# A change to a kernel

A Trainium2 kernel in raw Bass. Each change is traced through the code before it is run; then its result is given, and at the end why.

## The inputs

From the reference program:

~~~python
kernel_name = 'mk_adaln_d1_jaxref_r8_c929d4'
~~~

The reference program's inputs, by name, type and shape:

~~~text
L0_attn_x: float32 [16, 256, 128]
L0_attn_ln1_w: float32 [128]
L0_attn_Wq: float32 [128, 128]
L0_attn_Wk: float32 [128, 128]
L0_attn_Wv: float32 [128, 128]
L0_attn_rel_bias: float32 [32, 16]
L0_attn_scale: float32 [16]
L0_attn_Wo: float32 [128, 128]
L0_attn_ln2_w: float32 [128]
L0_attn_W1: float32 [128, 512]
L0_attn_W2: float32 [512, 128]
L0_ffn_gate_w: float32 [32, 128]
L0_ffn_w1: float32 [32, 128, 96]
L0_ffn_w3: float32 [32, 128, 96]
L0_ffn_w2: float32 [32, 96, 128]
L0_ffn_e_bias: float32 [32]
L0_c: float32 [16, 128]
L0_wmod: float32 [128, 768]
~~~

## The kernel

This version passes the check below. Parts that the changes do not touch are left out, as marked.

~~~python
from contextlib import ExitStack
import numpy as np
import concourse.bass as bass
from concourse import mybir
ALU = mybir.AluOpType
ACT = mybir.ActivationFunctionType
F32 = mybir.dt.float32
BF16 = mybir.dt.bfloat16
I32 = mybir.dt.int32
U32 = mybir.dt.uint32
AX_X = mybir.AxisListType.X
RMAX = bass.bass_isa.ReduceOp.max
P = 128
NB, SEQ, D = 16, 256, 128
TPB = SEQ // P
NT = NB * TPB
H, HD = 16, 8
HID = 512
NBUCKET, MAXDIST = 32, 128
NE, TOPK, INNER = 32, 4, 96
LN_EPS, RMS_EPS, KQ_EPS = 1e-5, 1e-6, 1e-6
MASKED = -1e30
SAFE = 80.0
RL = 3 * P
UNITS = H // 2
HW = SEQ + P
UW = 2 * HW
QH = 4
DW = 144
YROWS = NT * P * TOPK
REGION = NB * SEQ + P
DUMMY = NE * REGION
XTILES = NT * TOPK + NE
XG = 4
SLOTS = 64
LIVES = YROWS // (SLOTS * P)
YGROUP = 4
XSTEPS = XTILES // XG
GROUP = 4
NPAIR = NB // 2
S_A, S_B = 0, 2
PRE, CTX = 4, 6
def bucket_one_hot():
    out = np.zeros((NBUCKET, RL), np.float32)
    exact = NBUCKET // 2
    for d in range(1, SEQ):
        if d < exact:
            n = d
        else:
            big = np.log(np.float32(d) / np.float32(exact)) / np.float32(np.log(MAXDIST / exact))
            n = min(exact + int(np.float32(big * np.float32(NBUCKET - exact))), NBUCKET - 1)
        out[n, d + P - 1] = 1.0
    return out
def build(nc, x, ln1_w, Wq, Wk, Wv, rel_bias, scale, Wo, ln2_w, W1, W2, gate_w, w1, w3, w2, e_bias, c, wmod,
          onehot, out):
    ctx = ExitStack()
    with ctx:
        def sb(name, shape, dt=F32):
            return ctx.enter_context(nc.sbuf_tensor(name, shape, dt))
        def sem(name):
            return ctx.enter_context(nc.semaphore(name))
        def dram(name, shape):
            return nc.dram_tensor(name, shape, F32, kind="Internal").ap()
# ... lines 64 to 68 left out
        ident = sb("ident", [P, P])
# ... lines 70 to 97 left out
        X = sb("X", [P, NT, D])
        YQ = sb("YQ", [P, NT * D + GROUP * TPB * TOPK * DW])
        Y = YQ[:, 0:NT * D].rearrange("p (n d) -> p n d", d=D)
        BIAS = sb("BIAS", [P, UNITS, UW])
# ... lines 102 to 110 left out
        XH = sb("XH", [P, TPB, D])
        hT = [sb(f"hT{i}", [P, SEQ]) for i in range(2)]
        HB = [sb(f"HB{i}", [P, TPB, D]) for i in range(2)]
        ssq = [sb(f"ssq{i}", [P, TPB]) for i in range(2)]
        hsq = sb("hsq", [P, TPB, D])
        QKN = sb("QKN", [P, 2 * TPB * P])
        QKR = sb("QKR", [P, 2 * TPB * P])
        sq = QKR
        RAW = [sb(f"RAW{i}", [P, TPB, 3 * D]) for i in range(2)]
        head_of = sb("head_of", [P, H])
        hmask = sb("hmask", [P, QH])
        QKT = YQ[:, NT * D:]
        QM = [QKT[:, i * (QH + 1) * SEQ:i * (QH + 1) * SEQ + QH * SEQ].rearrange("p (j t) -> p j t", j=QH)
              for i in range(2)]
        KT = [QKT[:, i * (QH + 1) * SEQ + QH * SEQ:(i + 1) * (QH + 1) * SEQ] for i in range(2)]
        V = [sb(f"V{i}", [P, TPB, H, 32]) for i in range(2)]
        NARG = 2 * TPB * H + TPB
# ... lines 128 to 132 left out
        L = [sb(f"L{i}", [P, UW]) for i in range(2)]
        LM = sb("LM", [P, UW])
        PR = [sb(f"PR{i}", [P, UW]) for i in range(4)]
        YT = sb("YT", [P, H // 4, SEQ])
        rden = sb("rden", [P, TPB, H])
        YN = sb("YN", [P, TPB, D])
        YNT = sb("YNT", [P, SEQ])
        raw_flat = [RAW[i][:, :, :].rearrange("p t d -> p (t d)") for i in range(2)]
        mT = [raw_flat[i][:, 0:SEQ] for i in range(2)]
        YS = [raw_flat[i][:, SEQ:SEQ + TPB * D].rearrange("p (t d) -> p t d", t=TPB) for i in range(2)]
# ... lines 143 to 150 left out
        ROWS = [f.rearrange("p (t k w) -> p t k w", t=TPB, k=TOPK) for f in h2_flat]
# ... lines 152 to 158 left out
        OH = [sb(f"OH{i}", [P, TPB, TOPK, NE], BF16) for i in range(2)]
        OHT = sb("OHT", [P, TPB, TOPK, NE])
# ... lines 161 to 198 left out
        G = [f[:, i * TPB * TOPK * D:(i + 1) * TPB * TOPK * D].rearrange("p (t k d) -> p t k d", t=TPB, k=TOPK)
# ... lines 200 to 202 left out
        def summed_on_pe(b):
            return b % 3 != 2
        PS = ctx.enter_context(nc.psum_tensor("PS", [P, 8, 512], F32))
# ... lines 206 to 221 left out
        def at(b, *batches):
            return isinstance(b, int) and b in batches
        def bank(b, n=512, m=0):
            return PS[:, b, m:m + n]
        def pair_of(b, n):
            return [(b, n), (b + 1, n + 1)]
        def all_turns(eng, turn, entered=False):
            pairs = [pair_of(2 * k, 2 * (k % 2)) for k in range(NPAIR)]
            def pair(k):
                return pairs[k] if 0 <= k < NPAIR else []
            def one(k):
                turn(pair(k), pair(k - 1), pair(k - 2) if k > 2 else [], pair(k + 1), k, (k - 1) // 2)
            for k in range(3 if entered else 2, NPAIR + 2):
                one(k)
        def settle(eng):
            eng.sem_inc(s["settled"], 1)
        class Steps:
            def __init__(self, eng, name, start=0, alone=False):
                self.eng, self.sem, self.n, self.at, self.alone = eng, s[name], start, 0, alone
            def __call__(self, ins):
                ins.then_inc(self.sem, 1)
                self.n += 1
                return ins
            def wait(self):
                self.eng.wait_ge(self.sem, self.at + self.n)
                if self.alone:
                    settle(self.eng)
# ... lines 249 to 265 left out
        def mean_var(dve, step, r, mean=mean, var=var, tmp=rstd, st1=st1, st2=st2):
            step.wait()
            step(dve.tensor_tensor(st1[:, r], stats[:, r, 1], stats[:, r, 4], ALU.add))
            step(dve.tensor_tensor(st2[:, r], stats[:, r, 1], stats[:, r, 4], ALU.subtract))
            step(dve.tensor_tensor(tmp[:, r], stats[:, r, 2], stats[:, r, 5], ALU.add))
            step.wait()
            step(dve.tensor_scalar(mean[:, r], st1[:, r], 0.5, None, ALU.mult))
            step(dve.scalar_tensor_tensor(st2[:, r], st2[:, r], 0.25, st2[:, r], ALU.mult, ALU.mult))
            step.wait()
            step(dve.scalar_tensor_tensor(var[:, r], tmp[:, r], 1.0 / D, st2[:, r], ALU.mult, ALU.add))
        def load_many(engine, table, at, top, n=8):
            return nc.values_load_multi_w_load_instructions(
                table[:, bass.ds(at, n)], engines=[engine], min_val=0, max_val=top,
                skip_runtime_bounds_check_because="every entry is clamped where the table is made")[1]
        def row_stats(dve, step, src):
            for n in range(NT):
                last = dve.bn_stats(stats[:, n, :], src[:, n, :])
            step(last)
        def tok(buf, b, t=0, n=1):
            return buf[:, bass.ds(b * TPB + t, n), :]
        def tok1(buf, b, t):
            return tok(buf, b, t).rearrange("p a d -> p (a d)")
        @block.sync
        def _(sp):
# ... lines 290 to 304 left out
            def rows_of_mod(first, n):
                return bass.AP(mod_rows.tensor, first * 6 * D, [[0, P], [6 * D, n], [1, 2 * D]])
            sp.dma_start(moda[:, 0:4, :, :].rearrange("p b m d -> p b (m d)"), rows_of_mod(0, 4)).then_inc(s["ld_moda0"], 16)
            sp.wait_ge(s["wr_dist"], 16)
            def replicate(j):
                sp.dma_start(dist_rep[j::QH, :, :].rearrange("h p l -> p h l"),
                             bass.AP(dist_row.tensor, j * RL, [[0, P], [QH * RL, QH], [1, RL]])
                             ).then_inc(s[f"rep_dist{j}"], 16)
            def skew(j):
                sp.wait_ge(s[f"rep_dist{j}"], 16)
                heads = BIAS[:, 2 * j:2 * j + 2, :].rearrange("p u (i w) -> p (u i) w", w=HW)
                for first, w in ((0, SEQ), (SEQ, P)):
                    src = bass.AP(dist_rep.tensor, j * P * RL + P, [[RL - 1, P], [QH * P * RL, QH], [1, w]])
                    sp.dma_start(heads[:, :, first:first + w], src).then_inc(s[f"ld_bias{j}"], 16)
            replicate(0)
# ... lines 320 to 327 left out
            skew(3)
            for dst, src in (*((wo[g * QH * HD:(g + 1) * QH * HD, :], Wo.rearrange("(c g d) n -> g c d n", c=QH, g=QH)[g])
                               for g in range(QH)),
                             (w1s[:, :], W1), (w2s[:, :, :], W2.rearrange("(c p) d -> p c d", p=P)),
                             (ln2[:, :], ln2_w.rearrange("(p a) -> p a", a=1)),
                             (ebias[:, :], e_bias.rearrange("(a e) -> a e", a=1).to_broadcast([P, NE])),
                             (w2e[:, :, :], w2.rearrange("e i d -> i e d"))):
                sp.dma_start(dst, src).then_inc(s["ld_v"], 16)
            sp.wait_ge(s["zero_ready"], 1)
            sp.dma_start(bass.AP(xs.tensor, NB * SEQ * DW, [[DW, P], [REGION * DW, NE], [1, DW]]),
                         pad_row[:, :].unsqueeze(1).to_broadcast([P, NE, DW])).then_inc(s["zero_done"], 16)
            sp.dma_start(xs[DUMMY:DUMMY + P, :], pad_row[:, :]).then_inc(s["zero_done"], 16)
            sp.wait_ge(s["h_ready"], NB)
# ... lines 341 to 353 left out
            def rows_at(i):
                return load_many(mybir.EngineType.SP, rows_of, i * XG, DUMMY)
            def load_pair(rows, buf):
                for j in range(2 * XG):
                    sp.dma_start(xg[buf + j // XG][:, j % XG, :],
                                 xs[bass.ds(rows[j], P), :]).then_inc(s[f"x_rows{buf + j // XG}"], 16)
# ... lines 360 to 381 left out
        def _(pool):
            st = Steps(pool, "pool_s")
            st(pool.memset(ident[:, :], 0.0))
            st(pool.memset(identb[:, :], 0.0))
            st(pool.memset(tri[:, :], 1.0))
            st(pool.memset(rest[:, :], 1.0))
            st.wait()
            for m in (ident, identb):
                last = pool.affine_select(out=m[:, :], in_=m[:, :], compare_op=ALU.not_equal, fill=1.0, base=0,
                                          pattern=[[-1, P]], channel_multiplier=1)
# ... lines 392 to 419 left out
            STEPS_N = 15
            def scale_h(b, par):
                pool.wait_ge(s["xh_ready"], b + 1)
                settle(pool)
                pool.tensor_tensor(HB[par][:, :, :], XH[:, :, :], moda[:, bass.ds(b, 1), 1, :].to_broadcast([P, TPB, D]),
                                   ALU.mult).then_inc(s["h_scaled"], 1)
            def shift_h(b, par):
                pool.wait_ge(s["h_scaled"], b + 1)
                settle(pool)
                pool.tensor_tensor(HB[par][:, :, :], HB[par][:, :, :],
                                   moda[:, bass.ds(b, 1), 0, :].to_broadcast([P, TPB, D]), ALU.add).then_inc(s["h_ready"], 1)
            def keep_h(b, par):
                pool.wait_ge(s["h_ready"], b + 1)
                settle(pool)
                pool.tensor_copy(tok(Y, b, 0, TPB), HB[par][:, :, :]).then_inc(s["h_kept"], 1)
            def h_rows(b, par):
                if b >= 2:
                    pool.wait_ge(s["hT_ready"], b - 1)
                    settle(pool)
                scale_h(b, par)
                shift_h(b, par)
                keep_h(b, par)
            def squares(b, par):
                pool.wait_ge(s["raw_done"], b + 1)
                settle(pool)
                qk = RAW[par][:, :, 0:2 * D].rearrange("p t (q d) -> p t q d", q=2)
                pool.tensor_tensor(sq[:, :].rearrange("p (q t d) -> p t q d", q=2, t=TPB), qk, qk,
                                   ALU.mult).then_inc(s["sq_done"], 1)
            def norms(b, hb=None, par=None):
# ... lines 449 to 454 left out
                step(pool.tensor_tensor(arg[:, 0:nqk].rearrange("p (q t h) -> p q t h", q=2, t=TPB),
                                        nt1[:, 0:nqk].rearrange("p (q t h) -> p q t h", q=2, t=TPB),
                                        em[:, :].unsqueeze(1).unsqueeze(3).to_broadcast([P, 2, TPB, H]), ALU.add))
                step.wait()
                step(pool.tensor_scalar(rs[:, :].bitcast(I32), arg[:, :].bitcast(I32), -0.5, float(0x5f3759df),
# ... lines 460 to 478 left out
            def values(b, par):
                pool.wait_ge(s["rs_done"], b + 1)
                if not at(b, 0):
                    pool.wait_ge(s["pv_done"], (b - 1) * 4 + 2)
                settle(pool)
                for t in range(TPB):
                    last = pool.tensor_scalar(V[par][:, t, :, 0:HD].rearrange("p (g c) d -> p c g d", c=QH),
                                              RAW[par][:, t, 2 * D:3 * D].rearrange("p (c g d) -> p c g d", c=QH, g=QH),
                                              rs[:, nqk + t:nqk + t + 1], None, ALU.mult)
                last.then_inc(s["v_ready"], 1)
            def row_max(b, units):
                with pool.If(big == 1):
                    for u in units:
                        pool.wait_ge(s["g_in"], b * UNITS + u + 1)
                        settle(pool)
                        pool.partition_all_reduce(LM[:, :], L[u % 2][:, :], P, RMAX).then_inc(s["g_max"], 1)
            def sequence(b, par, left=NB):
                row_max(b, range(0, 2))
                if left >= 1:
                    values(b + 1, 1 - par)
                row_max(b, range(2, 4))
                if left >= 2:
                    squares(b + 2, par)
                    if left >= 4:
                        pool.wait_ge(s["hT_ready"], b + 3)
                        settle(pool)
                        norms(b + 2, b + 4, par)
                    else:
                        norms(b + 2)
                row_max(b, range(4, UNITS))
            pool.wait_ge(s["ld_moda0"], 16)
            settle(pool)
            h_rows(0, 0)
            h_rows(1, 1)
            squares(0, 0)
            h_rows(2, 0)
            values(0, 0)
            squares(1, 1)
            pool.wait_ge(s["hT_ready"], 2)
            settle(pool)
            norms(1, 3, 1)
# ... lines 520 to 530 left out
            def scatter(g):
                for j in range(GROUP):
                    b = g * GROUP + j
                    pool.wait_ge(s["pos_ready"], b + 1)
                    pool.wait_ge(s["h2_copies"], b + 1)
                    settle(pool)
                    for t in range(TPB):
                        for k in range(TOPK):
                            pool.indirect_dma_start(
                                out=xs, out_offset=bass.IndirectOffsetOnAxis(
                                    ap=posi[j][:, t * TOPK + k:t * TOPK + k + 1], axis=0),
                                in_=ROWS[j][:, t, k, :], in_offset=None).then_inc(s[f"scat{j}"], 16)
# ... lines 543 to 562 left out
        def _(act):
            xv = x.rearrange("b (t p) d -> p (b t) d", p=P)
            act.dma_start(X[:, 0:8, :], xv[:, 0:8, :]).then_inc(s["ld_x0"], 16)
            act.sem_inc(s["exp_done"], 2)
            act.wait_ge(s["ld_c"], 16)
            act.activation(cth[:, :], csb[:, :], ACT.Tanh, scale=0.5).then_inc(s["sc_act"], 1)
            for i in range(1, 4):
                act.dma_start(X[:, i * 8:(i + 1) * 8, :], xv[:, i * 8:(i + 1) * 8, :]).then_inc(s["ld_x"], 16)
            def make_hT(b, par):
                act.wait_ge(s["xt_done"], b + 1)
                if not at(b, 0, 1):
                    act.wait_ge(s["qkv_done"], b - 1)
                act.activation(hT[par][:, :], bank(CTX, SEQ), ACT.Copy)
                for t in range(TPB):
                    last = act.activation(hsq[:, t, :], HB[par][:, t, :], ACT.Square, accum_out=ssq[par][:, t:t + 1])
                last.then_inc(s["hT_ready"], 1)
            def raw(b, par):
                act.wait_ge(s["qkv_done"], b + 1)
                act.activation(RAW[par][:, :, :], PS[:, PRE:PRE + TPB, 0:3 * D], ACT.Copy).then_inc(s["raw_done"], 1)
            def qk_heads(b, par):
                act.wait_ge(s["qkt_done"], 2 * b + 1)
                act.activation(KT[par], bank(PRE, SEQ, SEQ), ACT.Copy)
                for j in range(2):
                    last = act.activation(QM[par][:, j, 0:SEQ - 1], bank(PRE, SEQ - 1, 1), ACT.Identity,
                                          scale=hmask[:, j:j + 1])
                last.then_inc(s["qkt_act"], 1)
            def x_hat(b):
                act.wait_ge(s["h_scaled"], b)
                for t in range(TPB):
                    last = act.activation(XH[:, t, :], tok1(X, b, t), ACT.Identity,
                                          bias=nmr[:, bass.ds(b * TPB + t, 1)], scale=rstd[:, bass.ds(b * TPB + t, 1)])
                last.then_inc(s["xh_ready"], 1)
            def exp(b, u):
                act.wait_ge(s["l_ready"], b * UNITS + u + 1 + 2)
                if u % 2 == 0:
                    act.wait_ge(s["pv_done"], b * 4 + u // 2 + 1)
                act.activation(PR[u % 4][:, :], L[u % 2][:, :], ACT.Exp).then_inc(s["exp_done"], 1)
            def context(b, half):
                act.wait_ge(s["pv_done"], b * 4 + 2 * half + 2 + 2)
                if half == 0 and not at(b, 0):
                    act.wait_ge(s["o2_done"], b)
                v = bank(CTX + half).rearrange("p (g t) -> p g t", t=SEQ)
                act.activation(YT[:, 2 * half:2 * half + 2, 1:SEQ], v[:, :, 0:SEQ - 1], ACT.Copy)
                act.activation(YT[:, 2 * half:2 * half + 2, 0:1], v[:, :, SEQ - 1:SEQ], ACT.Copy
                               ).then_inc(s["yt_ready"], 1)
            def yn_T(b):
                act.wait_ge(s["o4_done"], b + 1)
                act.activation(YNT[:, :], bank(CTX + 1, SEQ), ACT.Copy).then_inc(s["ynt_ready"], 1)
            def stage(b, n):
                act.wait_ge(s["y_ready"], b + 1)
                if not at(b, 0, 1):
                    act.wait_ge(s["m_t"], b - 1)
                act.activation(YS[n % 2], tok(Y, b, 0, TPB), ACT.Copy).then_inc(s["ys_staged"], 1)
            def sequence(b, par, first=False, left=NB):
                exp(b, 0)
                exp(b, 1)
                if not first:
                    context(b - 1, 1)
                if left == 0:
                    act.wait_ge(s["v_ready"], NB)
                    act.wait_ge(s["qn_done"], NB)
                    stage(0, 0)
                    stage(1, 1)
                if left >= 2:
                    raw(b + 2, par)
                exp(b, 2)
                exp(b, 3)
                if left >= 1:
                    qk_heads(b + 1, 1 - par)
                exp(b, 4)
                exp(b, 5)
                context(b, 0)
                if not first:
                    yn_T(b - 1)
                exp(b, 6)
                if left >= 3:
                    make_hT(b + 3, 1 - par)
                exp(b, 7)
                if left >= 5:
                    x_hat(b + 5)
            make_hT(0, 0)
            raw(0, 0)
            make_hT(1, 1)
            raw(1, 1)
            act.wait_ge(s["ss_ready"], 1)
# ... lines 648 to 658 left out
            def m_evac(b, n):
                act.wait_ge(s["m_t"], b + 1)
                act.activation(mT[n % 2], bank(0, SEQ), ACT.Copy).then_inc(s["m_tev"], 1)
            def relu(b, n):
                act.wait_ge(s["m_hid"], b + 1)
                act.activation(hid[n % 2][:, :, :].rearrange("p (a c) t -> p a (c t)", a=2), PS[:, 1:3, :],
                               ACT.Relu).then_inc(s["relu_act"], 1)
            def normal(b, n, k, used):
                act.wait_ge(s["ln_ready"], k + 1)
                if not at(b, 0, 1, 2, 3):
                    act.wait_ge(s[f"scat{n}"], used * (16 * TPB * TOPK))
                for t in range(TPB):
                    c_ = (n % 2) * TPB + t
                    last = act.activation(H2[n][:, t, :], tok1(X, b, t), ACT.Identity, bias=nmr_g[:, c_:c_ + 1],
                                          scale=rstd_g[:, c_:c_ + 1])
                last.then_inc(s["xn_ready"], 1)
            def routed(b, n):
                act.wait_ge(s["r_t"], b + 1)
                act.activation(H2T[n % 2], bank(4, SEQ), ACT.Copy).then_inc(s["r_tev"], 1)
                act.wait_ge(s["r_lg"], b + 1)
                act.activation(th[n % 2][:, :, :].rearrange("p t e -> p (t e)"), bank(5, TPB * NE),
                               ACT.Tanh, scale=0.5).then_inc(s["r_th"], 1)
            def copies(b, n):
                act.activation(ROWS[n][:, :, 1:TOPK, 0:D], H2[n].unsqueeze(2).to_broadcast([P, TPB, TOPK - 1, D]),
                               ACT.Copy)
                act.activation(ROWS[n][:, :, :, D + 1], place_no[:, bass.ds(b * TPB * TOPK, TPB * TOPK)]
                               .rearrange("p (t k) -> p t k", t=TPB), ACT.Copy).then_inc(s["h2_copies"], 1)
            def turn(products, rows, places, nxt, k, used):
                for i, batch in enumerate(products):
                    m_evac(*batch)
                    if i > 0 and not places:
                        for row in rows:
                            normal(*row, k, used)
                    relu(*batch)
                if places or not products:
                    for batch in rows:
                        normal(*batch, k, used)
# ... lines 696 to 701 left out
            m_evac(0, 0)
            context(NB - 1, 1)
            relu(0, 0)
            yn_T(NB - 1)
# ... lines 706 to 722 left out
            def silu(i, par):
                act.wait_ge(s["gu_pe"], i + 1)
                act.wait_ge(s["a_dve"], i + 1)
                act.activation(sg[par].rearrange("p (a b i) -> p a b i", a=2, b=2),
                               PS[:, 2 + 2 * par:4 + 2 * par, 0:4 * INNER]
                               .rearrange("p a (b g i) -> p a b g i", b=2, g=2)[:, :, :, 0, :],
                               ACT.Silu).then_inc(s["sg_act"], 1)
            def a_T(i, par):
                act.wait_ge(s["at_pe"], i + 1)
                act.wait_ge(s["y_pe"], i + 1)
                act.activation(aT[par][0:INNER, :], PS[0:INNER, 2 + 2 * par, :], ACT.Copy).then_inc(s["at_act"], 1)
            act.sem_inc(s["at_act"], 2)
            def rows_ev(i, par):
                act.wait_ge(s["xt_pe"], i + 1)
                act.activation(xgT[par], bank(par), ACT.Copy).then_inc(s["xg_ev"], 1)
            def clear(n):
                if n < SLOTS // XG * LIVES:
# ... lines 740 to 743 left out
                    if n >= SLOTS // XG and m % 16 == 0:
                        act.wait_ge(s[f"yst{m // 16}"], 16 * 16)
                    act.activation(YQ[:, m * D:(m + XG) * D], zero[:, :].to_broadcast([P, XG * D]), ACT.Copy)
                    act.activation(yidx[:, m:m + XG].bitcast(F32), zero[:, :].to_broadcast([P, XG]), ACT.Copy
                                   ).then_inc(s["yz"], 1)
                elif n < XSTEPS:
                    act.sem_inc(s["yz"], 1)
            def step(i):
                if i + 1 < XSTEPS:
                    silu(i + 1, (i + 1) % 2)
                if i + 2 < XSTEPS:
                    rows_ev(i + 2, i % 2)
                a_T(i, i % 2)
                clear(i + 2)
# ... lines 758 to 772 left out
        def _(pe):
            pe.sem_inc(s["pv_done"], 2)
            pe.wait_ge(s["ident_ready"], 1)
            pe.wait_ge(s["sc_dve"], 1)
            pe.transpose(bank(0, NB), cth[:, :], ident[0:NB, 0:NB]).then_inc(s["sc_pe"], 1)
            pe.wait_ge(s["sc_dve"], 2)
            pe.wait_ge(s["ld_wm"], 16)
# ... lines 780 to 783 left out
            pe.wait_ge(s["ld_w"], 16 * 5)
            pe.transpose(bank(4, NE), gate[:, :], ident[0:NE, 0:NE]).then_inc(s["gt_pe"], 1)
            pe.wait_ge(s["gt_dve"], 1)
            def h_T(b, par):
                pe.wait_ge(s["h_ready"], b + 1)
                if not at(b, 0):
                    pe.wait_ge(s["hT_ready"], b)
                if not at(b, 0, 1, 2):
                    pe.wait_ge(s["yt_ready"], 2 * (b - 3) + 1)
                for t in range(TPB):
                    last = pe.transpose(bank(CTX, P, t * P), HB[par][:, t, :], ident[:, :])
                last.then_inc(s["xt_done"], 1)
            def qkv(b, par):
                pe.wait_ge(s["hT_ready"], b + 1)
                if at(b, 1):
                    pe.wait_ge(s["raw_done"], 1)
                elif not at(b, 0):
                    pe.wait_ge(s["qkt_act"], b - 1)
                    pe.wait_ge(s["qkt_dve"], b - 1)
                for t in range(TPB):
                    last = pe.matmul(bank(PRE + t, 3 * D), hT[par][:, t * P:(t + 1) * P], wqkv[:, :], start=True, stop=True)
                last.then_inc(s["qkv_done"], 1)
            def qk_T(b, raws):
                pe.wait_ge(s["qn_done"], b + 1)
                pe.wait_ge(s["raw_done"], raws)
                for qk in range(2):
                    for t in range(TPB):
                        last = pe.transpose(bank(PRE, P, qk * SEQ + t * P), QKN[:, (qk * TPB + t) * P:(qk * TPB + t + 1) * P],
                                            ident[:, :])
                last.then_inc(s["qkt_done"], 1)
                for t in range(TPB):
                    last = pe.transpose(bank(PRE + 1, P, t * P), QKN[:, t * P:(t + 1) * P], ident[:, :])
                last.then_inc(s["qkt_done"], 1)
            def pair(b, par, j):
                if j == 0:
                    pe.wait_ge(s["qkt_act"], b + 1)
                if j == 2:
                    pe.wait_ge(s["qkt_dve"], b + 1)
                pe.wait_ge(s["l_ready"], b * UNITS + 2 * j + 2)
                for quad in range(QH):
                    r = slice(quad * QH * HD, (quad + 1) * QH * HD)
                    pe.matmul(bank(S_A + quad, SEQ), KT[par][r, 0:P], QM[par][r, j, :], start=True, stop=True)
                for quad in range(QH):
                    r = slice(quad * QH * HD, (quad + 1) * QH * HD)
                    last = pe.matmul(bank(S_A + quad, P, SEQ), KT[par][r, P:SEQ], QM[par][r, j, P:SEQ],
                                     start=True, stop=True)
                    if quad == 1:
                        last.then_inc(s["qk_done"], 1)
                last.then_inc(s["qk_done"], 1)
            def products(b, par, g, h_done=None):
                pe.wait_ge(s["exp_done"], b * UNITS + 2 * g + 2 + 2)
                if g == 0:
                    pe.wait_ge(s["v_ready"], b + 1)
                    pe.wait_ge(s["hT_ready"], h_done)
                    if not at(b, 0):
                        pe.wait_ge(s["yt_ready"], 2 * b - 1)
                if g == 2 and not at(b, 0):
                    pe.wait_ge(s["y_ready"], b)
                dst = bank(CTX + g // 2, SEQ, (g % 2) * SEQ)
                for j in range(4):
                    h, pr = 4 * g + j, PR[(2 * g + j // 2) % 4]
                    o = dst[32 * j:32 * j + 32, :]
                    pe.matmul(o, V[par][:, 0, h, :], pr[:, (j % 2) * HW:(j % 2) * HW + SEQ],
                              start=True, stop=False, skip_group_check=True)
                for j in range(4):
                    h, pr = 4 * g + j, PR[(2 * g + j // 2) % 4]
                    o = dst[32 * j:32 * j + 32, :]
                    last = pe.matmul(o[:, P:SEQ], V[par][:, 1, h, :], pr[:, (j % 2) * HW + SEQ:(j % 2 + 1) * HW],
                                     start=False, stop=True, skip_group_check=True)
                last.then_inc(s["pv_done"], 1)
            def ctx_T(b, heads=None):
                pe.wait_ge(s["yt_ready"], 2 * b + 2)
                if heads is not None:
                    pe.wait_ge(s["qkt_act"], heads)
                    pe.wait_ge(s["qkt_dve"], heads)
                for t in range(TPB):
                    for g in range(H // 4):
                        last = pe.transpose(bank(PRE + t, P, g * P), YT[:, g, t * P:(t + 1) * P], ident[:, :])
                last.then_inc(s["o2_done"], 1)
            def yn_T(b):
                pe.wait_ge(s["o3_done"], b + 1)
                for t in range(TPB):
                    last = pe.transpose(bank(CTX + 1, P, t * P), YN[:, t, :], ident[:, :])
                last.then_inc(s["o4_done"], 1)
            def y_out(b):
                pe.wait_ge(s["ynt_ready"], b + 1)
                for t in range(TPB):
                    last = pe.matmul(bank(CTX + 1, P, SEQ + t * P), YNT[:, t * P:(t + 1) * P], wo[:, :], start=True, stop=True)
                last.then_inc(s["o5_done"], 1)
            def sequence(b, par, first=False, left=NB):
                if not first:
                    products(b - 1, 1 - par, 3)
                if left >= 2:
                    qkv(b + 2, par)
                pair(b, par, 1)
                products(b, par, 0, b + 3 if left >= 2 else NB)
                if left >= 1:
                    qk_T(b + 1, b + 3 if left >= 2 else NB)
                pair(b, par, 2)
                products(b, par, 1)
                if not first:
                    ctx_T(b - 1, b + 2 if left >= 1 else NB)
                pair(b, par, 3)
                if not first:
                    yn_T(b - 1)
                if left >= 3:
                    h_T(b + 3, 1 - par)
                if not first:
                    y_out(b - 1)
                if left >= 1:
                    pair(b + 1, 1 - par, 0)
                products(b, par, 2)
            h_T(0, 0)
            qkv(0, 0)
# ... lines 898 to 910 left out
            def m_transposes(b, n):
                pe.wait_ge(s["ys_staged"], b + 1)
                for t in range(TPB):
                    last = pe.transpose(bank(0, P, t * P), YS[n % 2][:, t, :], ident[:, :])
                last.then_inc(s["m_t"], 1)
            def hidden(b, n):
                pe.wait_ge(s["m_tev"], b + 1)
                for ch in range(HID // P):
                    last = pe.matmul(bank(1 + ch // 2, SEQ, (ch % 2) * SEQ), w1s[:, ch * P:(ch + 1) * P],
                                     mT[n % 2], start=True, stop=True)
                last.then_inc(s["m_hid"], 1)
            def mlp_out(b, n):
                pe.wait_ge(s["relu_act"], b + 1)
                if at(b, 1):
                    pe.wait_ge(s["y_ready"], NB)
                elif not at(b, 0):
                    pe.wait_ge(s["z_done"], b)
                for t in range(TPB):
                    for ch in range(HID // P):
                        last = pe.matmul(bank(3 + 4 * (n % 2), P, t * P), hid[n % 2][:, ch, t * P:(t + 1) * P], w2s[:, ch, :],
                                         start=(ch == 0), stop=(ch == HID // P - 1))
                last.then_inc(s["m_z"], 1)
            def logits(b, n):
                pe.wait_ge(s["h2_ready"], b + 1)
                for t in range(TPB):
                    last = pe.transpose(bank(4, P, t * P), H2[n][:, t, :], ident[:, :])
                last.then_inc(s["r_t"], 1)
                pe.wait_ge(s["r_tev"], b + 1)
                for t in range(TPB):
                    last = pe.matmul(bank(5, NE, t * NE), H2T[n % 2][:, t * P:(t + 1) * P], gateT[:, :],
                                     start=True, stop=True)
                last.then_inc(s["r_lg"], 1)
            def count(at, left, right, start=False):
                for k in range(TOPK):
                    last = pe.matmul(bank(6, NE, at * NE), left[:, :], right[:, k, :], start=start and k == 0, stop=True,
                                     skip_group_check=True)
                return last
            def all_before(n):
                count(0, rest, OH[n % 2][:, 0, :, :])
                return count(0, onesb, OH[n % 2][:, 1, :, :])
            def ranks(b, n):
                pe.wait_ge(s["r_mask"], b + 1)
                if not at(b, 0):
                    all_before(n + 1)
                    count(1, rest, OH[(n + 1) % 2][:, 1, :, :])
                count(0, tri, OH[n % 2][:, 0, :, :], start=at(b, 0))
                count(1, onesb, OH[n % 2][:, 0, :, :])
                count(1, tri, OH[n % 2][:, 1, :, :]).then_inc(s["r_rank"], 1)
            def turn(products, rows, places, nxt, k, used):
                for i in range(2):
                    if products:
                        m_transposes(*products[i])
                    if places and i == 0:
                        ranks(*places[0])
                    if products:
                        hidden(*products[i])
                        mlp_out(*products[i])
                if places:
                    ranks(*places[1])
# ... lines 970 to 972 left out
            m_transposes(0, 0)
            products(NB - 1, 1, 3)
            pe.wait_ge(s["l_ready"], NB * UNITS + 2)
            pe.wait_ge(s["w1_scaled"], 1)
# ... lines 977 to 998 left out
            for j in range(4):
                last = pe.matmul(PS[0:1, 1, j * P:(j + 1) * P], tv[:, j:j + 1], ident[:, :], start=True, stop=True)
            last.then_inc(s["tv_pe"], 1)
            pe.wait_ge(s["tv_ready"], 2)
            for j in range(3):
                last = pe.matmul(PS[0:1, 0, j * P:(j + 1) * P], tv[:, 4 + j:5 + j], ident[:, :], start=True, stop=True)
            last.then_inc(s["tw_pe"], 1)
            pe.wait_ge(s["t_ready"], 1)
# ... lines 1007 to 1010 left out
            def rows_T(i, buf, turn):
                pe.wait_ge(s[f"x_rows{buf}"], 16 * XG * (turn + 1))
                for j in range(XG):
                    last = pe.transpose(bank(buf % 2, P, j * P), xg[buf][:, j, 0:P], ident[:, :])
                last.then_inc(s["xt_pe"], 1)
            def gate_up(i, par, experts):
                pe.wait_ge(s["xg_ev"], i + 1)
                pe.wait_ge(s["at_act"], i + 1)
                settle(pe)
                for j, e in enumerate(experts):
                    last = pe.matmul(bank(2 + 2 * par + j // 2, 2 * INNER, (j % 2) * 2 * INNER),
                                     xgT[par][:, j * P:(j + 1) * P], w13[:, bass.ds(e * (2 * INNER), 2 * INNER)],
                                     start=True, stop=True)
                last.then_inc(s["gu_pe"], 1)
            def a_T(i, par):
                pe.wait_ge(s["a_dve"], i + 1 + 2)
                for j in range(XG):
                    last = pe.transpose(PS[0:INNER, 2 + 2 * par, j * P:(j + 1) * P], aa[par][:, j * INNER:(j + 1) * INNER],
                                        ident[:, :])
                last.then_inc(s["at_pe"], 1)
            def down(i, par, experts):
                pe.wait_ge(s["at_act"], i + 1 + 2)
                pe.wait_ge(s["y_ev"], i * XG + XG)
                settle(pe)
                for j, e in enumerate(experts):
                    last = pe.matmul(bank(6 + par, P, j * P), aT[par][0:INNER, j * P:(j + 1) * P], w2f[:, bass.ds(e * D, D)],
                                     start=True, stop=True)
                last.then_inc(s["y_pe"], 1)
            pe.sem_inc(s["y_pe"], 2)
            def experts(i, n):
                return load_many(mybir.EngineType.PE, e_of, i * XG, NE - 1, n * XG)
# ... lines 1042 to 1073 left out
            for b in range(NB):
                if summed_on_pe(b):
# ... lines 1076 to 1079 left out
                    for k in range(TOPK):
                        last = pe.matmul(bank(n % 4, SEQ), ident[:, :], G[r][:, :, k, :], start=(k == 0), stop=(k == TOPK - 1))
                    last.then_inc(s["ks_pe"], 1)
                    if b + len(G) < NB:
# ... lines 1084 to 1087 left out
        def _(dve):
# ... lines 1089 to 1094 left out
            def layer_stats(first, n):
                for i in range(first, first + n):
                    last = dve.bn_stats(stats[:, i, :], X[:, i, :])
                st(last)
# ... lines 1099 to 1117 left out
            def x_hat(b):
                if not at(b, 0):
                    dve.wait_ge(s["h_scaled"], b)
                for t in range(TPB):
                    last = dve.tensor_scalar(XH[:, t, :], tok1(X, b, t), mean[:, bass.ds(b * TPB + t, 1)],
                                              rstd[:, bass.ds(b * TPB + t, 1)], ALU.subtract, ALU.mult)
                last.then_inc(s["xh_ready"], 1)
            def sums(b, par):
                dve.wait_ge(s["sq_done"], b + 1)
                dve.tensor_reduce(nt1[:, 0:nqk], sq[:, :].rearrange("p (n d) -> p n d", d=HD), AX_X, ALU.add)
                dve.tensor_scalar(arg[:, nqk:], ssq[par][:, :], 1.0 / D, RMS_EPS, ALU.mult, ALU.add
                                  ).then_inc(s["ss_ready"], 1)
            def normalize_qk(b, par):
                dve.wait_ge(s["rs_done"], b + 1)
                for t in range(TPB):
                    last = dve.tensor_tensor(
                        QKN[:, :].rearrange("p (q t h d) -> p q t h d", q=2, t=TPB, h=H)[:, :, t, :, :],
                        RAW[par][:, t, 0:2 * D].rearrange("p (q h d) -> p q h d", q=2, h=H),
                        rs[:, 0:nqk].rearrange("p (q t h) -> p q t h", q=2, t=TPB)[:, :, t, :].unsqueeze(3)
                        .to_broadcast([P, 2, H, HD]), ALU.mult)
                last.then_inc(s["qn_done"], 1)
            def q_heads(b, par):
                dve.wait_ge(s["qkt_done"], 2 * b + 2)
                dve.tensor_tensor(QM[par][:, 2:QH, 0:SEQ - 1],
                                  bank(PRE + 1, SEQ - 1, 1).unsqueeze(1).to_broadcast([P, QH - 2, SEQ - 1]),
                                  hmask[:, 2:QH].unsqueeze(2).to_broadcast([P, QH - 2, SEQ - 1]), ALU.mult
                                  ).then_inc(s["qkt_dve"], 1)
            def add(b, u):
                at = S_A if u % 2 == 0 else S_B
                def plus_bias():
                    dve.wait_ge(s["exp_done"], b * UNITS + u + 1)
                    dve.wait_ge(s["qk_done"], b * UNITS + u + 1)
                    return dve.tensor_tensor(L[u % 2][:, :].rearrange("p (j w) -> p j w", j=2), PS[:, at:at + 2, 0:HW],
                                             BIAS[:, u, :].rearrange("p (j w) -> p j w", j=2), ALU.add)
                with dve.If(big == 1):
                    plus_bias().then_inc(s["g_in"], 1)
                    dve.wait_ge(s["g_max"], b * UNITS + u + 1)
                    m = LM[:, :].rearrange("p (j w) -> p j w", j=2)
                    v = L[u % 2][:, :].rearrange("p (j w) -> p j w", j=2)
                    dve.tensor_tensor(m[:, :, P:SEQ], m[:, :, P:SEQ], m[:, :, SEQ:], ALU.max).then_inc(s["g_dve"], 1)
                    dve.wait_ge(s["g_dve"], b * UNITS + u + 1)
                    dve.tensor_tensor(v[:, :, 0:SEQ], v[:, :, 0:SEQ], m[:, :, 0:SEQ], ALU.subtract)
                    dve.tensor_tensor(v[:, :, SEQ:], v[:, :, SEQ:], m[:, :, P:SEQ], ALU.subtract).then_inc(s["l_ready"], 1)
                with dve.Else():
                    plus_bias().then_inc(s["l_ready"], 1)
            def normalize(b):
                dve.wait_ge(s["o2_done"], b + 1)
                v = PS[:, PRE:PRE + TPB, :].rearrange("p t (h s) -> p t h s", s=32)
                dve.reciprocal(rden[:, :, :], v[:, :, :, HD]).then_inc(s["c_s"], 1)
                dve.wait_ge(s["c_s"], b + 1)
                dve.tensor_tensor(YN[:, :, :].rearrange("p t (h d) -> p t h d", d=HD), v[:, :, :, 0:HD],
                                  rden[:, :, :].unsqueeze(3).to_broadcast([P, TPB, H, HD]), ALU.mult).then_inc(s["o3_done"], 1)
            def y_rows(b):
                dve.wait_ge(s["o5_done"], b + 1)
                dve.wait_ge(s["h_kept"], b + 1)
                dve.tensor_tensor(tok(Y, b, 0, TPB), bank(CTX + 1, SEQ, SEQ).rearrange("p (t d) -> p t d", t=TPB),
                                  tok(Y, b, 0, TPB), ALU.add).then_inc(s["y_ready"], 1)
                dve.wait_ge(s["y_ready"], b + 1)
                for t in range(TPB):
                    last = dve.bn_stats(stats[:, bass.ds(b * TPB + t, 1), :].rearrange("p a s -> p (a s)"), tok1(Y, b, t))
                if at(b, NB - 2, NB - 1):
                    st(last)
            def zero_bias(j):
                dve.wait_ge(s[f"ld_bias{j}"], 32)
                dve.memset(BIAS[:, 2 * j:2 * j + 2, :].rearrange("p u (i w) -> p u i w", w=P)[:, :, 1:6:3, P - 1], 0.0)
                dve.memset(BIAS[:, 2 * j:2 * j + 2, :].rearrange("p u (i w) -> p u i w", w=P)[:, :, 2:6:3, P - 1], 0.0
                           ).then_inc(s["bias0"], 1)
                dve.wait_ge(s["bias0"], j + 1)
            def sequence(b, par, first=False, left=NB):
                if first:
                    zero_bias(0)
                add(b, 0)
                add(b, 1)
                if left >= 1:
                    normalize_qk(b + 1, 1 - par)
                if first:
                    zero_bias(1)
                add(b, 2)
                add(b, 3)
                if left >= 2:
                    sums(b + 2, par)
                if left >= 1:
                    q_heads(b + 1, 1 - par)
                if first:
                    zero_bias(2)
                add(b, 4)
                add(b, 5)
                if not first:
                    normalize(b - 1)
                if first:
                    zero_bias(3)
                add(b, 6)
                add(b, 7)
                if not first:
                    y_rows(b - 1)
# ... lines 1213 to 1243 left out
            dve.wait_ge(s["ident_ready"], 1)
            st(dve.tensor_reduce(head_of[:, :], ident[:, :].rearrange("p (h d) -> p h d", h=H), AX_X, ALU.add))
            st.wait()
            st(dve.tensor_reduce(hmask[:, :], head_of[:, :].rearrange("p (c j) -> p j c", j=QH), AX_X, ALU.add))
            st.wait()
            st(dve.tensor_scalar(hmask[:, :], hmask[:, :], srep[:, 0:1], None, ALU.mult))
# ... lines 1250 to 1276 left out
            st(dve.tensor_tensor(arg[:, 0:nqk].rearrange("p (q t h) -> p q t h", q=2, t=TPB),
                                 nt1[:, 0:nqk].rearrange("p (q t h) -> p q t h", q=2, t=TPB),
                                 em[:, :].unsqueeze(1).unsqueeze(3).to_broadcast([P, 2, TPB, H]), ALU.add))
            st.wait()
            rsqrt(dve, st, rs[:, :], arg[:, :], nt1[:, :], nt2[:, :])
# ... lines 1282 to 1300 left out
            def y_roots(first, n):
                r = slice(first, first + n)
                mean_var(dve, st, r)
                st.wait()
                st(dve.tensor_tensor(st1[:, r], mean[:, r], mean[:, r], ALU.mult))
                st.wait()
                st(dve.scalar_tensor_tensor(var[:, r], st1[:, r], RMS_EPS, var[:, r], ALU.add, ALU.add))
                st.wait()
                rsqrt(dve, st, rstd[:, r], var[:, r], st1[:, r], st2[:, r])
                st.wait()
# ... lines 1311 to 1314 left out
            STEPS_M, STEPS_R, STEPS_G = 4, 11, 17
            def mlp_out(b, n, j):
# ... lines 1317 to 1323 left out
                dve.wait_ge(s["z_done"], b + 1 + 1)
                step(dve.tensor_tensor(zt[:, :, :], zt[:, :, :], modb[:, bass.ds(b, 1), 0, :].to_broadcast([P, TPB, D]),
                                       ALU.mult))
                step.wait()
# ... lines 1328 to 1346 left out
            def modulated(b, n):
                step = Steps(dve, "h_s")
                step.at = b
                dve.wait_ge(s["xn_ready"], b + 1)
                step(dve.tensor_tensor(H2[n], H2[n], modb[:, bass.ds(b, 1), 2, :].to_broadcast([P, TPB, D]), ALU.mult))
                step.wait()
                dve.tensor_tensor(H2[n], H2[n], modb[:, bass.ds(b, 1), 1, :].to_broadcast([P, TPB, D]),
                                  ALU.add).then_inc(s["h2_ready"], 1)
# ... lines 1355 to 1392 left out
            def place(b, j):
# ... lines 1394 to 1404 left out
                assert step.n == STEPS_R, step.n
            def turn(products, rows, places, nxt, k, used):
                for i in range(2):
                    if places and i == 0:
# ... lines 1409 to 1498 left out
            def rows_ev(i, buf, first=False):
                dve.wait_ge(s["xt_pe"], i + 1)
                if not first:
                    dve.wait_ge(s["y_ev"], i * XG - XG)
                dve.tensor_copy(tag[buf][:, :, :], xg[buf][:, :, D:D + 2]).then_inc(s["xt_ev"], 1)
            def act_mul(i, par):
                dve.wait_ge(s["sg_act"], i + 1)
                dve.tensor_tensor(aa[par].rearrange("p (a b i) -> p a b i", a=2, b=2),
                                  sg[par].rearrange("p (a b i) -> p a b i", a=2, b=2),
                                  PS[:, 2 + 2 * par:4 + 2 * par, 0:4 * INNER]
                                  .rearrange("p a (b g i) -> p a b g i", b=2, g=2)[:, :, :, 1, :],
                                  ALU.mult).then_inc(s["a_dve"], 1)
            def y_evac(i, par, buf):
                slots = load_many(mybir.EngineType.DVE, slots_of, i * XG, SLOTS, XG)
                dve.wait_ge(s["y_pe"], i + 1 + 2)
                dve.wait_ge(s["yz"], i + 1)
                for k in range(XG):
                    dve.wait_ge(s["y_ev"], i * XG + (2 * XG + k))
                    settle(dve)
                    to = YQ[:, bass.ds(slots[k] * D, D)]
                    dve.scalar_tensor_tensor(to, bank(6 + par, D, k * D), tag[buf][:, k, 0:1], to, ALU.mult, ALU.add)
                    at_ = yidx[:, bass.ds(slots[k], 1)]
                    dve.tensor_tensor(at_, at_, tag[buf][:, k, 1:2], ALU.add).then_inc(s["y_ev"], 1)
            def step(i, n, left=XSTEPS):
                if left >= 1:
                    act_mul(i + 1, (n + 1) % 2)
                if left >= 2:
                    rows_ev(i + 2, (n + 2) % 4, first=at(i, 0, 1))
                if not at(i, 0):
                    y_evac(i - 1, (n + 1) % 2, (n + 3) % 4)
# ... lines 1529 to 1541 left out
            for b in range(NB):
                r, o = b % len(G), acc[b % 4]
                if summed_on_pe(b):
                    dve.wait_ge(s["ks_pe"], n + 1)
                    dve.tensor_tensor(o, bank(n % 4, SEQ).rearrange("p (t d) -> p t d", t=TPB),
                                      modb[:, b:b + 1, 3, :].to_broadcast([P, TPB, D]), ALU.mult).then_inc(s["acc_s"], 1)
                    n += 1
                    dve.wait_ge(s["acc_s"], n)
                else:
# ... lines 1551 to 1556 left out
                    if b + len(G) < NB:
                        dve.sem_inc(s[f"g_free{r}"], 1)
                    dve.tensor_tensor(o, o, modb[:, b:b + 1, 3, :].to_broadcast([P, TPB, D]), ALU.mult).then_inc(s["sum_s"], 1)
                    m += 1
                    dve.wait_ge(s["sum_s"], 3 * m)
                dve.tensor_tensor(tok(X, b, 0, TPB), tok(X, b, 0, TPB), o, ALU.add).then_inc(s["acc_ready"], 1)
NAMES = ["x", "ln1_w", "Wq", "Wk", "Wv", "rel_bias", "scale", "Wo", "ln2_w", "W1", "W2", "gate_w", "w1", "w3", "w2",
         "e_bias", "c", "wmod"]
def kernel(L0_attn_x, L0_attn_ln1_w, L0_attn_Wq, L0_attn_Wk, L0_attn_Wv, L0_attn_rel_bias, L0_attn_scale,
# ... lines 1566 to 1574 left out
    for name, value in zip(NAMES + ["onehot"], values):
        a = np.ascontiguousarray(value)
        arrays[f"in_{name}"] = a
        args.append(nc.dram_tensor(f"in_{name}", a.shape, mybir.dt.from_np(a.dtype), kind="ExternalInput").ap())
    out = nc.dram_tensor("out", (NB, SEQ, D), F32, kind="ExternalOutput").ap()
# ... lines 1580 to 1583 left out
~~~

## The check

Each version is built for the chip and then run in the instruction-level simulator with its race detector on. The run must end, and the outputs must be finite and agree with the reference within bounds. A version can fail by a data race, a semaphore race, a deadlock, NaN or inf, wrong values, a read of memory that it has not written, or a refusal by the build. The simulator fills memory that was never written with NaN and refuses most reads of bytes that still belong to an earlier tile.

## Change 1, to the kernel above

~~~diff
--- before.py
+++ after.py
@@ -494,11 +494,12 @@
                         pool.partition_all_reduce(LM[:, :], L[u % 2][:, :], P, RMAX).then_inc(s["g_max"], 1)
             def sequence(b, par, left=NB):
                 row_max(b, range(0, 2))
+                if left >= 2:
+                    squares(b + 2, par)
                 if left >= 1:
                     values(b + 1, 1 - par)
                 row_max(b, range(2, 4))
                 if left >= 2:
-                    squares(b + 2, par)
                     if left >= 4:
                         pool.wait_ge(s["hT_ready"], b + 3)
                         settle(pool)
@@ -580,7 +581,7 @@
                 act.wait_ge(s["qkv_done"], b + 1)
                 act.activation(RAW[par][:, :, :], PS[:, PRE:PRE + TPB, 0:3 * D], ACT.Copy).then_inc(s["raw_done"], 1)
             def qk_heads(b, par):
-                act.wait_ge(s["qkt_done"], 2 * b + 1)
+                act.wait_ge(s["qkt_done"], b + 1)
                 act.activation(KT[par], bank(PRE, SEQ, SEQ), ACT.Copy)
                 for j in range(2):
                     last = act.activation(QM[par][:, j, 0:SEQ - 1], bank(PRE, SEQ - 1, 1), ACT.Identity,
@@ -616,8 +617,6 @@
             def sequence(b, par, first=False, left=NB):
                 exp(b, 0)
                 exp(b, 1)
-                if not first:
-                    context(b - 1, 1)
                 if left == 0:
                     act.wait_ge(s["v_ready"], NB)
                     act.wait_ge(s["qn_done"], NB)
@@ -626,6 +625,8 @@
                 if left >= 2:
                     raw(b + 2, par)
                 exp(b, 2)
+                if not first:
+                    context(b - 1, 1)
                 exp(b, 3)
                 if left >= 1:
                     qk_heads(b + 1, 1 - par)
@@ -811,9 +812,6 @@
                         last = pe.transpose(bank(PRE, P, qk * SEQ + t * P), QKN[:, (qk * TPB + t) * P:(qk * TPB + t + 1) * P],
                                             ident[:, :])
                 last.then_inc(s["qkt_done"], 1)
-                for t in range(TPB):
-                    last = pe.transpose(bank(PRE + 1, P, t * P), QKN[:, t * P:(t + 1) * P], ident[:, :])
-                last.then_inc(s["qkt_done"], 1)
             def pair(b, par, j):
                 if j == 0:
                     pe.wait_ge(s["qkt_act"], b + 1)
@@ -871,11 +869,11 @@
                     last = pe.matmul(bank(CTX + 1, P, SEQ + t * P), YNT[:, t * P:(t + 1) * P], wo[:, :], start=True, stop=True)
                 last.then_inc(s["o5_done"], 1)
             def sequence(b, par, first=False, left=NB):
-                if not first:
-                    products(b - 1, 1 - par, 3)
                 if left >= 2:
                     qkv(b + 2, par)
                 pair(b, par, 1)
+                if not first:
+                    products(b - 1, 1 - par, 3)
                 products(b, par, 0, b + 3 if left >= 2 else NB)
                 if left >= 1:
                     qk_T(b + 1, b + 3 if left >= 2 else NB)
@@ -1137,9 +1135,9 @@
                         .to_broadcast([P, 2, H, HD]), ALU.mult)
                 last.then_inc(s["qn_done"], 1)
             def q_heads(b, par):
-                dve.wait_ge(s["qkt_done"], 2 * b + 2)
+                dve.wait_ge(s["qkt_done"], b + 1)
                 dve.tensor_tensor(QM[par][:, 2:QH, 0:SEQ - 1],
-                                  bank(PRE + 1, SEQ - 1, 1).unsqueeze(1).to_broadcast([P, QH - 2, SEQ - 1]),
+                                  bank(PRE, SEQ - 1, 1).unsqueeze(1).to_broadcast([P, QH - 2, SEQ - 1]),
                                   hmask[:, 2:QH].unsqueeze(2).to_broadcast([P, QH - 2, SEQ - 1]), ALU.mult
                                   ).then_inc(s["qkt_dve"], 1)
             def add(b, u):
~~~

### Trace

1. Hunks in order.
 - Pool `sequence`: `squares(b + 2, par)` moves ahead of `values(b + 1, 1 - par)` (RAW, sq, V; `raw_done`, `sq_done`, `v_ready`).
 - ACT `qk_heads`: the `qkt_done` target goes from 2b+1 to b+1.
 - ACT `sequence`: `context(b - 1, 1)` moves from before `raw` to after `exp(b, 2)` (bank 7, YT, `yt_ready`).
 - PE `qk_T`: the second set of Q transposes into bank 5, with its increment, is removed.
 - PE `sequence`: `products(b - 1, 1 - par, 3)` moves behind `qkv(b + 2)` and `pair(b, par, 1)`.
 - DVE `q_heads`: waits for b+1 and reads bank PRE, which is 4, not bank 5.

2. Does the new `qkt_done` count agree? One increment per batch remains, on the fourth transpose: batch 0 gives 1, batch 7 gives 8, batch 15 gives 16. Both waits ask for b+1. Transposes complete in program order on PE, so Q at bank 4 columns 0:256 and K at 256:512 are complete. `bank(PRE, SEQ - 1, 1)` holds the same Q values that bank 5 held. The counts and values agree.

3. Can PE and ACT now block each other? Take b=1. `pair(1, 1, 1)` needs `l_ready` 12, hence `add(1, 1)`, which needs `exp_done` 10 (exp(0,7), with the preset of 2) and `qk_done` 10 from `pair(1, 0)` in the previous sequence. Then `products(0, .., 3)` needs `exp_done` 10, already met. `exp(1, 2)` needs `pv_done` 6, which it supplies. `context(0, 1)` needs the same 6. `ctx_T(0)` comes later on PE. No cycle arises.

4. Does `qkv(b + 2)` lose an order on banks 4 and 5 by moving ahead? Their earlier reader is DVE `normalize(b - 2)`. In PE sequence b-1, `pair(b, .., 0)` waits `l_ready` 8b+2, hence `add(b - 1, 7)`, which follows that `normalize` on DVE. `yn_T(b - 2)` waits `o3_done` as well. Still ordered.

5. Bank 7 and YT: `context(b - 1, 1)` waits for `products(b - 1, 3)`, and `context(b - 1, 0)` earlier waited `o2_done` b-1. The next `products(b, .., 2)` into bank 7 follows `ctx_T(b - 1)`, which waits `yt_ready` 2b. This move is closed.

6. Pool order: can `raw(b + 2)` overwrite RAW[par] while `values(b)` reads columns 2D:3D? Formerly `values(b)` preceded `squares(b + 1)`, whose `sq_done` fed `sums(b + 1)`, then `add(b - 1, 4)` and later exps on ACT. Now that `sq_done` comes before `values(b)`. While ACT's `x_hat(b + 4)` runs, its `h_scaled` wait lies behind `scale_h(b + 3)`, requested after `values(b)`. In the last batches there is no `x_hat`. For b=13, `make_hT(15)` depends on h rows made before `values(13)`; `v_ready` 14 is awaited only in `products(13, .., 0)`, behind `qkv(15)`. ACT `raw(15)` awaits `qkv_done` 16 alone. No printed line orders them. `norms` is partly left out, but it sits after `values` and its `rs_done` is consumed by DVE after `add(13, 1)`. A possible race on RAW[1] remains.

7. Does `squares(b + 2)` overwrite sq too early? `sums(b + 1)` is the reader; the wait between it and the overwrite would sit in left-out lines of `norms(b + 1)`, so it is not judged.

8. Who touches bank 4 after `qkt_done`? ACT runs `act.activation(KT[par], bank(PRE, SEQ, SEQ), ACT.Copy)` and two Identity reads of `bank(PRE, SEQ - 1, 1)`. DVE runs `q_heads` on `bank(PRE, SEQ - 1, 1)`, all 128 partitions. Both are released by the same value: for batch 1, `qkt_done` 2. The passing code read bank 5 on DVE and bank 4 on ACT.

9. Does something else separate them? For b=0, ACT reaches `qk_heads(1)` after `exp(0, 3)`, which waits for `add(0, 3)`. DVE reaches `q_heads(1)` after `add(0, 3)` and `sums(2)`. Neither waits for `qkt_act` or `qkt_dve`; only PE does. Batch 8 and batch 15 run the same way. The Trainium skill's PSUM page states that two engines on one bank and quadrant at once raise PSUM_COLLISION, ScalarE read against VectorE read included, and that colliding readers mostly get wrong data. This one is unordered at every batch.

10. Weighing: waits are satisfiable and addressed values are right. The shared bank 4 read is met first, from the earliest heads onward; the RAW overwrite comes late and is only possible. The forecast is a PSUM bank conflict between ACT and DVE.

Verdict before the run: it fails with a data race (chance of passing: 8 in 100).

### Result

The version failed with a data race.

~~~text
PsumBankConflict: PSUM bank conflict (core 0): DVE READ(PS) and the earlier Activation READ(PS) both use PSUM bank 4, partitions 0-31, and nothing orders them: the earlier instruction is Activation instruction #19 and engine DVE is only synchronized with Activation instructions through #13.
Prior Instruction I-2259 : ACT Activation out=[dt.float32@YQ_set+4352:[[8704, 128], [1, 255]]] in=[dt.float32@PS_set+2049:[[4096, 128], [1, 255]], 0, dt.float32@hmask_set+1:[[4, 128], [1, 1]], 0] func=ActivationFunctionType.Identity  update:S[qkt_act]++1
Current Instruction I-7556 : DVE TensorTensor wait:S[qkt_done]>=1 out=[dt.float32@YQ_set+4608:[[8704, 128], [256, 2], [1, 255]]] in=[dt.float32@PS_set+2049:[[4096, 128], [0, 2], [1, 255]], dt.float32@hmask_set+2:[[4, 128], [1, 2], [0, 255]]] op=AluOpType.mult  update:S[qkt_dve]++1
~~~

## Trying a fix

Steps 8 and 9 found it: I-2259 in `qk_heads` and I-7556 in `q_heads` read bank 4, here for batch 0 (`qkt_done` 1). DVE needs a wait on `qkt_act`. Step 6's overwrite also needs mending: `raw(b)` must wait for `values(b - 2)`.

~~~diff
--- before.py
+++ after.py
@@ -579,4 +579,6 @@
                 last.then_inc(s["hT_ready"], 1)
             def raw(b, par):
+                if not at(b, 0, 1):
+                    act.wait_ge(s["v_ready"], b - 1)
                 act.wait_ge(s["qkv_done"], b + 1)
                 act.activation(RAW[par][:, :, :], PS[:, PRE:PRE + TPB, 0:3 * D], ACT.Copy).then_inc(s["raw_done"], 1)
@@ -1137,4 +1139,5 @@
             def q_heads(b, par):
                 dve.wait_ge(s["qkt_done"], b + 1)
+                dve.wait_ge(s["qkt_act"], b + 1)
                 dve.tensor_tensor(QM[par][:, 2:QH, 0:SEQ - 1],
                                   bank(PRE, SEQ - 1, 1).unsqueeze(1).to_broadcast([P, QH - 2, SEQ - 1]),
~~~

ACT's bank 4 reads for a batch now finish before DVE's read. `qk_heads(b + 1)` needs only adds through `add(b, 3)`, which DVE has issued, so no cycle arises. `values(b)` needs products that PE issues before `raw(b + 2)` is blocking anything, and it protects RAW in the last batches. The new risk is a cycle in a left-out prologue line or another order lost by the Pool move; both look unlikely. Chance of passing: 83 in 100.

The patched version passed the check.

The run confirms that DVE's added wait on `qkt_act` removes the bank 4 conflict without a deadlock; the patched version was not run on a chip. It cures the fault and keeps the single set of Q transposes, but gives up the overlap of the two engines' reads. The reverse wait, on `qkt_dve` before ACT's reads, is another place, and no run tried it. No run tested the `v_ready` wait alone, so its need rests on the reading of the code and not on a run.

## Why change 1 failed

The Trainium skill's PSUM page gives the rule: two engines may not access one bank and quadrant at once, even when both only read. Before the change, separate banks protected these reads: ACT read bank 4 and DVE its own Q copy in bank 5. A chip would be harmed if the reads overlap; one semaphore value releases both, and nothing keeps them apart. This kernel on a chip is not run.

The trace in hindsight. The forecast was right. Steps 8 and 9 decided it. They worked batch 1; the message names batch 0, whose calls are in left-out lines, which fits step 10's "from the earliest heads onward". Recounted, step 3's values 12, 10 and 6 hold. Step 6's second fault stands in the failing code: for b=13, `raw(15)` has no printed order behind `values(13)`, though the run stopped earlier and did not test it. Its "No printed line orders them" holds only where `big` is not 1: with `big == 1`, `row_max(13, ...)` follows `values(13)` on Pool, `add(13, 0)` waits for its `g_max`, and `exp(13, 0)` waits for that add ahead of `raw(15)`. The patched version lacks it, since `act.wait_ge(s["v_ready"], b - 1)` makes `raw(15)` wait for 14. Step 7 rested on left-out lines of `norms` and stayed open in the trace.

To carry over. When a change drops a duplicate PSUM copy and sends a second engine to the first copy's bank, look for a wait between the two readers: a shared producer semaphore does not order them, and two engines' reads of one bank and quadrant still collide when they overlap.
